# A change to a kernel

A Trainium2 kernel in Tile for eight cores. Each change is traced through the code before it is run; then its result is given, and at the end why.

## The inputs

From the reference program:

~~~python
kernel_name = 'mk_conv_seq_d1_conv_nchw256_86b073'
~~~

The reference program's inputs, by name, type and shape, before any split over the cores:

~~~text
x: bfloat16 [32, 256, 56, 56]
L0_conv_w1: bfloat16 [128, 128, 3, 3]
L0_conv_w2: bfloat16 [128, 128, 3, 3]
L0_conv_bn1_gamma: bfloat16 [128]
L0_conv_bn1_beta: bfloat16 [128]
L0_conv_bn1_mean: bfloat16 [128]
L0_conv_bn1_var: bfloat16 [128]
L0_conv_bn2_gamma: bfloat16 [128]
L0_conv_bn2_beta: bfloat16 [128]
L0_conv_bn2_mean: bfloat16 [128]
L0_conv_bn2_var: bfloat16 [128]
L0_conv_move0_bias: bfloat16 [128]
L0_conv_move1_bias: bfloat16 [128]
~~~

## The kernel

This version passes the check below.

~~~python
from concourse import mybir, bass
from concourse.libnrt import PhysicalAddress, logical_to_physical_core_id
from concourse.kernels.custom_comms.operand import get_peer_info
from concourse.masks import make_identity
BF = mybir.dt.bfloat16
F32 = mybir.dt.float32
OP = mybir.AluOpType
ACTF = mybir.ActivationFunctionType
EPS = 1e-5
NI = 4
HW = 56 * 56
CH = HW // 2
NCHUNK = 5 + 3 * NI
SLOTS = 4
ROWS = 7
G = 56 // ROWS
N = ROWS * 56
def input_shard_spec():
    return {}
def addr(arm, lg):
    return PhysicalAddress.from_phys(
        logical_to_physical_core_id(lg, arm.node_id_4), node_id=arm.node_id_4
    )
def kernel(tc, ins, outs):
    nc = tc.nc
    out = outs[0]
    x = ins["x"]
    ov = out.rearrange("(s k) (j f) h w -> k f j s (h w)", k=NI, f=4)
    pid = nc.sync.partition_id()
    root = pid == 0
    with (
        tc.sbuf_pool(name="const", bufs=1) as cst,
        tc.sbuf_pool(name="data", bufs=1) as dat,
        tc.sbuf_pool(name="work", bufs=3) as wk,
        tc.sbuf_pool(name="landp", bufs=SLOTS) as lp,
        tc.psum_pool(name="ps", bufs=5) as pp,
        tc.psum_pool(name="pss", bufs=1) as pss,
    ):
        A = [dat.tile([128, HW], BF, name=f"a{k}") for k in range(NI)]
        X2 = [[dat.tile([128, CH], BF, name=f"x2{k}{h}") for h in range(2)] for k in range(NI)]
        PU = [[dat.tile([128, CH], BF, name=f"pu{k}{h}") for h in range(2)] for k in range(NI // 2)]
        BA = [dat.tile([128, 58, 58], BF, name=f"ba{k}") for k in range(2)]
        BX = [dat.tile([128, 58, 58], BF, name=f"bx{k}") for k in range(2)]
        FA = dat.tile([128, HW], BF, name="fa")
        FX = dat.tile([128, CH], BF, name="fx")
        ident = cst.tile([128, 128], BF, name="ident")
        make_identity(nc, ident[:])
        prm = cst.tile([8, 128], BF, name="prm")
        prb = cst.tile([2, 128], BF, name="prb")
        pub = cst.tile([128, 2], BF, name="pub")
        w1r = cst.tile([128, 1152], BF, name="w1r")
        w2r = cst.tile([128, 1152], BF, name="w2r")
        xf = x.rearrange("b c h w -> b c (h w)")
        worker, feeder = pid != 0, pid == 1
        def own(k, lo, hi):
            return xf[bass.ds(pid * NI + k, 1), lo:hi, :].rearrange("o c f -> (o c) f")
        def half(h):
            return slice(CH * h, CH * h + CH)
        def load_pu(i, h):
            for b in range(2):
                nc.sync.dma_start(
                    out=PU[i][h][64 * b : 64 * b + 64, :], in_=own(2 * i + b, 192, 256)[:, half(h)]
                )
        def load_x2(k, **kw):
            for h in range(2):
                nc.sync.dma_start(out=X2[k][h][64:128, :], in_=own(k, 128, 192)[:, half(h)], **kw)
        def vec(n):
            return ins["L0_conv_" + n].rearrange("(o c) -> o c", o=1)
        bu0 = ins["L0_conv_move0_bias"].rearrange("(c o) -> c o", o=1)[64:128]
        bo1 = ins["L0_conv_move1_bias"].rearrange("(c t) -> c t", t=2)[:, 1:2]
        for h in range(2):
            nc.scalar.dma_start(out=pub[64 * h : 64 * h + 64, 0:1], in_=bu0)
            nc.scalar.dma_start(out=pub[64 * h : 64 * h + 64, 1:2], in_=bo1)
        for i, n in enumerate(["move0_bias", "move1_bias"]):
            nc.scalar.dma_start(out=prb[i : i + 1, :], in_=vec(n))
        for i, n in enumerate(["gamma", "beta", "mean", "var"]):
            nc.scalar.dma_start(out=prm[i : i + 1, :], in_=vec("bn1_" + n))
        for i, n in enumerate(["gamma", "beta", "mean", "var"]):
            nc.scalar.dma_start(out=prm[i + 4 : i + 5, :], in_=vec("bn2_" + n))
        load_pu(0, 0)
        nc.sync.dma_start(
            out=w1r[:], in_=ins["L0_conv_w1"].rearrange("o i h w -> o (i h w)")
        )
        for h in range(2):
            nc.sync.dma_start(out=A[0][:, half(h)], in_=own(0, 0, 128)[:, half(h)])
        load_pu(0, 1)
        load_x2(0)
        w2v = ins["L0_conv_w2"].rearrange("(j t) i h w -> t j (i h w)", t=2)
        for t in range(2):
            nc.sync.dma_start(out=w2r[64 * t : 64 * t + 64, :], in_=w2v[t])
        for h in range(2):
            load_pu(1, h)
        def bias_pu(i, h):
            p = PU[i][h][:]
            nc.vector.tensor_scalar(p, p, pubf[:, 0:1], pubf[:, 1:2], OP.add, OP.add)
        def bias_x2(k):
            for h in range(2):
                p = X2[k][h][64:128, :]
                nc.vector.tensor_scalar(p, p, b0x, None, OP.add)
        def border(t):
            nc.vector.memset(t[:, 0:1, :], 0.0)
            nc.vector.memset(t[:, 57:58, :], 0.0)
            nc.vector.memset(t[:, 1:57, 0:1], 0.0)
            nc.vector.memset(t[:, 1:57, 57:58], 0.0)
        pubf = cst.tile([128, 2], F32, name="pubf")
        nc.vector.tensor_copy(pubf[:], pub[:])
        border(BA[0])
        bias_pu(0, 0)
        def weights(wr, permute, nm):
            wb = cst.tile([128, 9, 128], BF, name="wb")
            wT = cst.tile([128, 9, 128], BF, name=f"wT{nm}")
            if permute:
                o = wb[:].rearrange("p k (t j) -> p k t j", t=2)
                i = wr[:].rearrange("p (j t k) -> p k t j", t=2, k=9)
                for k in range(9):
                    nc.vector.tensor_scalar(o[:, k], i[:, k], 0.0, 0.5, OP.is_ge, OP.subtract)
            else:
                i = wr[:].rearrange("p (c k) -> p k c", k=9)
                nc.vector.tensor_scalar(wb[:], i, 0.0, 0.5, OP.is_ge, OP.subtract)
            pt = pss.tile([128, 2, 8, 128], BF, name="pt")
            ptf = pt[:].rearrange("p a b c -> p (a b) c")
            for k in range(9):
                nc.tensor.transpose(ptf[:, k], wb[:, k], ident[:])
            nc.vector.tensor_copy(wT[:, 0:5], ptf[:, 0:5])
            nc.scalar.copy(wT[:, 5:9], ptf[:, 5:9])
            return wT
        def binarize(dst, src, r0, r1):
            nc.vector.tensor_scalar(
                dst[:, 1 + r0 : 1 + r1, 1:57],
                src.rearrange("p (h w) -> p h w", w=56),
                0.0, 0.5, OP.is_ge, OP.subtract,
            )
        w1T = weights(w1r, False, "1")
        def binarize_a(k, h):
            binarize(BA[k % 2], A[k][:, half(h)], 28 * h, 28 * h + 28)
        for h in range(2):
            binarize_a(0, h)
        pq = pss.tile([128, 6, 16], F32, name="pq")
        pr2 = prm[:].rearrange("r (j t) -> r t j", t=2)
        prb2 = prb[:].rearrange("r (j t) -> r t j", t=2)
        def columns(q, c0, rows, lo, hi):
            nc.tensor.matmul(
                pq[0:64, q, c0 : c0 + rows], lhsT=lo, rhs=ident[0:rows, 0:rows], start=True, stop=True
            )
            nc.tensor.matmul(
                pq[64:128, q, c0 : c0 + rows], lhsT=hi, rhs=ident[0:rows, 0:rows], start=True, stop=True
            )
        bl, bu, be, bo = prb[:, 0:64], prb[:, 64:128], prb2[:, 0], prb2[:, 1]
        for q, h in enumerate((bu, bo, bl, be)):
            columns(q, 0, 2, h, h)
        bv = cst.tile([128, 4, 2], F32, name="bv")
        nc.vector.tensor_copy(bv[:], pq[:, 0:4, 0:2])
        b0x, b1e = bv[64:128, 2, 0:1], bv[64:128, 3, 1:2]
        pq2 = pss.tile([128, 6, 16], F32, name="pq")
        pq = pq2
        columns(4, 0, 8, prm[:, 0:64], prm[:, 64:128])
        columns(5, 0, 8, pr2[:, 0], pr2[:, 1])
        pv = cst.tile([128, 2, 8], F32, name="pv")
        nc.vector.tensor_copy(pv[:], pq[:, 4:6, 0:8])
        def bn_vectors(q, base, nm):
            sd = cst.tile([128, 1], F32, name=f"sd{nm}")
            inv = cst.tile([128, 1], F32, name=f"inv{nm}")
            s = cst.tile([128, 1], F32, name=f"s{nm}")
            c = cst.tile([128, 1], F32, name=f"c{nm}")
            nc.vector.tensor_scalar(sd[:], pv[:, q, base + 3 : base + 4], EPS, None, OP.add)
            nc.scalar.activation(sd[:], sd[:], ACTF.Sqrt)
            nc.vector.reciprocal(sd[:], sd[:])
            nc.vector.tensor_tensor(inv[:], pv[:, q, base : base + 1], sd[:], OP.mult)
            nc.vector.tensor_scalar(s[:], inv[:], 4.0, None, OP.mult)
            nc.vector.tensor_tensor(c[:], pv[:, q, base + 2 : base + 3], inv[:], OP.mult)
            nc.vector.tensor_tensor(c[:], pv[:, q, base + 1 : base + 2], c[:], OP.subtract)
            return s, c
        s1, c1 = bn_vectors(0, 0, "1")
        s2, c2 = bn_vectors(1, 4, "2")
        hi1 = cst.tile([128, 1], F32, name="hi1")
        lo1 = cst.tile([128, 1], F32, name="lo1")
        nc.vector.memset(hi1[0:64], 1.0)
        nc.vector.memset(lo1[0:64], -1.0)
        nc.vector.tensor_scalar(hi1[64:128], b1e, 1.0, None, OP.add)
        nc.vector.tensor_scalar(lo1[64:128], b1e, -1.0, None, OP.add)
        nc.vector.tensor_tensor(c1[64:128], c1[64:128], b1e, OP.add)
        def conv(wT, src, g):
            ps = pp.tile([128, ROWS, 56], F32, name="ps")
            for k in range(9):
                dy, dx = divmod(k, 3)
                nc.tensor.matmul(
                    ps[:], lhsT=wT[:, k], rhs=src[:, ROWS * g + dy : ROWS * g + dy + ROWS, dx : dx + 56],
                    start=(k == 0), stop=(k == 8),
                )
            return ps
        gp = nc.gpsimd
        SYNC = mybir.DependencyInfo(mybir.DependencyClass.Sync, mybir.DependencyReason.DATA)
        def route(src, dst):
            i = get_peer_info(src, dst)
            return i.peer_pid, i.peer_routing_id, i.peer_dma_mask
        def arms():
            for arm in gp.switch_core_id(n=256):
                r = arm.logical % 8
                yield arm, r, [addr(arm, arm.logical - r + q) for q in range(8)]
        def signal(sem, local, arm, to, release):
            p, rid, mask = route(arm.pa, to)
            gp.remote_sem_update(sem, local, p, rid, mask & -mask, release=release)
        def transfer(dst, src, sem, local, arm, to):
            p, rid, mask = route(arm.pa, to)
            gp.remote_dma(dst, src, sem, local, p, rid, mask)
            return mask.bit_count()
        def top_up(sem, n):
            if n:
                gp.sem_inc(sem, n)
        slots = []
        ends = []
        def credit():
            i = len(slots)
            land = lp.tile([128, 7, CH], BF, name="land")
            cr = tc.alloc_semaphore(f"credit{i}")
            told = tc.alloc_semaphore(f"told{i}")
            slots.append((land, cr))
            ends.append((told, 7))
            now = tc.alloc_semaphore(f"now{i}")
            with tc.tile_critical(name=f"credit{i}", done={(now, 1): [land[:]]}):
                gp.clobber_nop([gp.lower_ap(land[:])])
                gp.sem_inc(now, 1)
                for arm, r, peers in arms():
                    if r == 0:
                        for q in range(1, 8):
                            signal(cr, told, arm, peers[q], [land[:]])
                    else:
                        top_up(told, 7)
        stores = []
        def store(land, parts):
            done = []
            for dst, src in parts:
                d = nc.sync.dma_start(out=dst, in_=src, cond=root)
                if len(stores) >= 2:
                    for e in stores[-2]:
                        tc.add_manual_dep(d.ins, e.ins.name, SYNC)
                done.append(d)
            stores.append(done)
        sent = [0]
        def send(tile, pieces, parts, credits=0):
            i = sent[0]
            sent[0] += 1
            while len(slots) < credits:
                credit()
            if i == len(slots):
                slots.append((lp.tile([128, 7, CH], BF, name="land"), None))
            land, cr = slots[i]
            got = tc.alloc_semaphore(f"got{i}")
            out_ = tc.alloc_semaphore(f"out{i}")
            n = len(pieces)
            ends.append((out_, 16 * n))
            issued = tc.alloc_semaphore(f"issued{i}")
            with tc.tile_critical(
                name=f"send{i}", done={(issued, 1): [land[:], tile[:]]}
            ):
                gp.clobber_nop([gp.lower_ap(land[:])])
                gp.keepalive_nop([gp.lower_ap(src) for _, _, src in pieces])
                for arm, r, peers in arms():
                    if r:
                        if cr is not None:
                            gp.wait_ge(cr, 1)
                        m = 0
                        for p0, p1, src in pieces:
                            w = src.shape[-1]
                            m += transfer(land[p0:p1, r - 1, 0:w], src, got, out_, arm, peers[0])
                        top_up(out_, 16 * n - m)
                        top_up(got, 80 * n)
                    else:
                        top_up(out_, 16 * n)
                gp.sem_inc(issued, 1)
            seen = tc.alloc_semaphore(f"seen{i}")
            with tc.tile_critical(name=f"arrived{i}", done={(seen, 1): [land[:]]}):
                nc.sync.clobber_nop([nc.sync.lower_ap(land[:])])
                nc.sync.wait_ge(got, 80 * n)
                nc.sync.sem_inc(seen, 1)
            store(land, parts(land))
        fsem = {}
        def feed(k):
            got, out_, done = (tc.alloc_semaphore(f"f{n}{k}") for n in ("got", "out", "issued"))
            fsem[k] = got, out_
            parts = [(A[k][:], FA[:])]
            parts += [(X2[k][h][64:128, :], FX[64 * h : 64 * h + 64, :]) for h in range(2)]
            with tc.tile_critical(
                name=f"feed{k}", done={(done, 1): [A[k][:], X2[k][0][:], X2[k][1][:], FA[:], FX[:]]}
            ):
                gp.clobber_nop([gp.lower_ap(d) for d, _ in parts])
                gp.keepalive_nop([gp.lower_ap(d) for _, d in parts])
                for arm, r, peers in arms():
                    if r == 1:
                        assert 48 == sum(transfer(d, f, got, out_, arm, peers[0]) for d, f in parts)
                    else:
                        top_up(out_, 48)
                    if r:
                        top_up(got, 48)
                gp.sem_inc(done, 1)
        def fed(k):
            seen = tc.alloc_semaphore(f"fed{k}")
            with tc.tile_critical(
                name=f"fed{k}", done={(seen, 1): [A[k][:], X2[k][0][:], X2[k][1][:]]}
            ):
                gp.clobber_nop([gp.lower_ap(t) for t in (A[k][:], X2[k][0][64:128, :], X2[k][1][64:128, :])])
                gp.wait_ge(fsem[k][0], 48)
                gp.sem_inc(seen, 1)
        def stage(k):
            if k > 1:
                free = tc.alloc_semaphore(f"free{k}")
                with tc.tile_critical(name=f"free{k}", done={(free, 1): [FA[:], FX[:]]}):
                    nc.sync.clobber_nop([nc.sync.lower_ap(t[:]) for t in (FA, FX)])
                    nc.sync.wait_ge(fsem[k - 1][1], 48)
                    nc.sync.sem_inc(free, 1)
            nc.sync.dma_start(out=FA[:], in_=xf[k, 0:128, :], cond=feeder)
            for h in range(2):
                nc.sync.dma_start(
                    out=FX[64 * h : 64 * h + 64, :], in_=xf[k, 128:192, half(h)], cond=feeder
                )
        def load(k):
            nc.sync.dma_start(out=A[k][:], in_=own(k, 0, 128), cond=worker)
            load_x2(k, cond=worker)
        def st(dst, src):
            nc.sync.dma_start(out=dst, in_=src, cond=root)
        def send_p(i, h, c0, c1_, credits=0):
            cs = slice(CH * h + c0, CH * h + c1_)
            def parts(land):
                return [
                    (ov[2 * i + b, 3][:, 1:, cs], land[64 * b : 64 * b + 64, :, 0 : c1_ - c0])
                    for b in range(2)
                ]
            send(PU[i][h], [(0, 128, PU[i][h][:, c0:c1_])], parts, credits)
        def own_p(i, h):
            for b in range(2):
                st(ov[2 * i + b, 3][:, 0, half(h)], PU[i][h][64 * b : 64 * b + 64, :])
        def send_q(k, credits):
            def parts(land):
                return [(ov[k, 1][:, 1:, half(h)], land[64 * h : 64 * h + 64]) for h in range(2)]
            a = A[k]
            send(a, [(64 * h, 64 * h + 64, a[64:128, half(h)]) for h in range(2)], parts, credits)
            st(ov[k, 1][:, 0, :], a[64:128, :])
        def send_r(k, h, credits):
            x2 = X2[k][h]
            def parts(land):
                return [(ov[k, 2 * q][:, 1:, half(h)], land[64 * q : 64 * q + 64]) for q in range(2)]
            send(x2, [(0, 128, x2[:])], parts, credits)
            for q in range(2):
                st(ov[k, 2 * q][:, 0, half(h)], x2[64 * q : 64 * q + 64, :])
        def evict(ps, s, c):
            t = wk.tile([128, N], F32, name="t")
            nc.scalar.activation(
                t[:], ps[:].rearrange("p h w -> p (h w)"), ACTF.Identity, bias=c[:], scale=s[:]
            )
            return t
        def conv1(k, mid=None):
            a, bx = A[k], BX[k % 2]
            for g in range(G):
                cs = slice(N * g, N * g + N)
                x2 = X2[k][g // (G // 2)][:, N * (g % (G // 2)) : N * (g % (G // 2)) + N]
                t = evict(conv(w1T, BA[k % 2], g), s1, c1)
                nc.vector.tensor_tensor(a[:, cs], t[:], a[:, cs], OP.add)
                nc.vector.tensor_scalar(x2[0:64], a[0:64, cs], 1.0, -1.0, OP.min, OP.max)
                nc.vector.tensor_scalar(
                    a[64:128, cs], a[64:128, cs], hi1[64:128], lo1[64:128], OP.min, OP.max
                )
                binarize(bx, x2, ROWS * g, ROWS * g + ROWS)
                if g == G // 2 and mid:
                    mid()
        def conv2(k, credits, mid=None):
            bx = BX[k % 2]
            for g in range(G):
                x2 = X2[k][g // (G // 2)][:, N * (g % (G // 2)) : N * (g % (G // 2)) + N]
                t = evict(conv(w2T, bx, g), s2, c2)
                nc.vector.tensor_tensor(x2, t[:], x2, OP.add)
                nc.vector.tensor_scalar(x2, x2, 1.0, -1.0, OP.min, OP.max)
                if g == G // 2 - 1:
                    send_r(k, 0, credits[0])
                if g == G // 2 and mid:
                    mid()
            send_r(k, 1, credits[1])
        def prepare(k):
            for h in range(2):
                binarize_a(k, h)
            bias_x2(k)
        with tc.manual_schedule():
            stage(1)
            load(1)
            send_p(0, 0, 0, CH // 2)
            own_p(0, 0)
            send_p(0, 0, CH // 2, CH)
            bias_pu(0, 1)
            for t in (BX[0], BA[1], BX[1]):
                border(t)
            bias_x2(0)
            send_p(0, 1, 0, CH)
            own_p(0, 1)
            feed(1)
            bias_pu(1, 0)
            send_p(1, 0, 0, CH)
            bias_pu(1, 1)
            own_p(1, 0)
            send_p(1, 1, 0, CH, 5)
            own_p(1, 1)
            stage(2)
            load(2)
            fed(1)
            conv1(0, lambda: prepare(1))
            w2T = weights(w2r, True, "2")
            send_q(0, 6)
            feed(2)
            conv1(1)
            send_q(1, 8)
            stage(3)
            load(3)
            fed(2)
            conv2(0, (9, 10), lambda: prepare(2))
            feed(3)
            conv1(2)
            send_q(2, 11)
            fed(3)
            conv2(1, (12, 13), lambda: prepare(3))
            conv1(3)
            send_q(3, 15)
            conv2(2, (16, 17))
            conv2(3, (17, 17))
            fin = tc.alloc_semaphore("fin")
            with tc.tile_critical(name="fin", done={(fin, 1): [FA[:], FX[:]]}):
                gp.keepalive_nop([gp.lower_ap(FA[:]), gp.lower_ap(FX[:])])
                for sem, n in ends + [(fsem[k][1], 48) for k in fsem]:
                    gp.wait_ge(sem, n)
                gp.sem_inc(fin, 1)
~~~

## The check

Each version is built for the chip and then run in the instruction-level simulator with its race detector on. The run must end, and the outputs must be finite and agree with the reference within bounds. A version can fail by a data race, a semaphore race, a deadlock, NaN or inf, wrong values, a read of memory that it has not written, or a refusal by the build. The simulator fills memory that was never written with NaN and refuses most reads of bytes that still belong to an earlier tile. Tile gives a tile its slot at its first write; tiles of one tag take their slots in the order in which the code first writes them, while other ready work may be reordered; a deadlock over slots is found when the kernel is built.

## Change 1, to the kernel above

~~~diff
--- before.py
+++ after.py
@@ -10,7 +10,7 @@
 NI = 4
 HW = 56 * 56
 CH = HW // 2
-NCHUNK = 5 + 3 * NI
+NCHUNK = 6 + 3 * NI
 SLOTS = 4
 ROWS = 7
 G = 56 // ROWS
@@ -52,44 +52,44 @@
         w2r = cst.tile([128, 1152], BF, name="w2r")
         xf = x.rearrange("b c h w -> b c (h w)")
         worker, feeder = pid != 0, pid == 1
-        def own(k, lo, hi):
-            return xf[bass.ds(pid * NI + k, 1), lo:hi, :].rearrange("o c f -> (o c) f")
+        apid = nc.scalar.partition_id()
+        def own(k, lo, hi, p=pid):
+            return xf[bass.ds(p * NI + k, 1), lo:hi, :].rearrange("o c f -> (o c) f")
         def half(h):
             return slice(CH * h, CH * h + CH)
-        def load_pu(i, h):
-            for b in range(2):
-                nc.sync.dma_start(
-                    out=PU[i][h][64 * b : 64 * b + 64, :], in_=own(2 * i + b, 192, 256)[:, half(h)]
-                )
-        def load_x2(k, **kw):
+        def load_pu(i, h, b, q=nc.sync, p=pid):
+            q.dma_start(
+                out=PU[i][h][64 * b : 64 * b + 64, :], in_=own(2 * i + b, 192, 256, p)[:, half(h)]
+            )
+        def load_x2(k, q=nc.sync, p=pid, **kw):
             for h in range(2):
-                nc.sync.dma_start(out=X2[k][h][64:128, :], in_=own(k, 128, 192)[:, half(h)], **kw)
+                q.dma_start(out=X2[k][h][64:128, :], in_=own(k, 128, 192, p)[:, half(h)], **kw)
         def vec(n):
             return ins["L0_conv_" + n].rearrange("(o c) -> o c", o=1)
         bu0 = ins["L0_conv_move0_bias"].rearrange("(c o) -> c o", o=1)[64:128]
         bo1 = ins["L0_conv_move1_bias"].rearrange("(c t) -> c t", t=2)[:, 1:2]
         for h in range(2):
-            nc.scalar.dma_start(out=pub[64 * h : 64 * h + 64, 0:1], in_=bu0)
-            nc.scalar.dma_start(out=pub[64 * h : 64 * h + 64, 1:2], in_=bo1)
+            nc.gpsimd.dma_start(out=pub[64 * h : 64 * h + 64, 0:1], in_=bu0)
+            nc.gpsimd.dma_start(out=pub[64 * h : 64 * h + 64, 1:2], in_=bo1)
+        load_pu(0, 0, 1, nc.scalar, apid)
         for i, n in enumerate(["move0_bias", "move1_bias"]):
             nc.scalar.dma_start(out=prb[i : i + 1, :], in_=vec(n))
         for i, n in enumerate(["gamma", "beta", "mean", "var"]):
             nc.scalar.dma_start(out=prm[i : i + 1, :], in_=vec("bn1_" + n))
+        load_x2(0, nc.scalar, apid)
         for i, n in enumerate(["gamma", "beta", "mean", "var"]):
             nc.scalar.dma_start(out=prm[i + 4 : i + 5, :], in_=vec("bn2_" + n))
-        load_pu(0, 0)
+        w2v = ins["L0_conv_w2"].rearrange("(j t) i h w -> t j (i h w)", t=2)
+        for t in range(2):
+            nc.scalar.dma_start(out=w2r[64 * t : 64 * t + 64, :], in_=w2v[t])
+        load_pu(0, 0, 0)
         nc.sync.dma_start(
             out=w1r[:], in_=ins["L0_conv_w1"].rearrange("o i h w -> o (i h w)")
         )
         for h in range(2):
             nc.sync.dma_start(out=A[0][:, half(h)], in_=own(0, 0, 128)[:, half(h)])
-        load_pu(0, 1)
-        load_x2(0)
-        w2v = ins["L0_conv_w2"].rearrange("(j t) i h w -> t j (i h w)", t=2)
-        for t in range(2):
-            nc.sync.dma_start(out=w2r[64 * t : 64 * t + 64, :], in_=w2v[t])
-        for h in range(2):
-            load_pu(1, h)
+        for b in range(2):
+            load_pu(0, 1, b)
         def bias_pu(i, h):
             p = PU[i][h][:]
             nc.vector.tensor_scalar(p, p, pubf[:, 0:1], pubf[:, 1:2], OP.add, OP.add)
@@ -380,10 +380,15 @@
             bias_x2(k)
         with tc.manual_schedule():
             stage(1)
+            own_p(0, 0)
+            for b in range(2):
+                load_pu(1, 0, b)
+            send_p(0, 0, 0, 392)
             load(1)
-            send_p(0, 0, 0, CH // 2)
-            own_p(0, 0)
-            send_p(0, 0, CH // 2, CH)
+            send_p(0, 0, 392, 784)
+            for b in range(2):
+                load_pu(1, 1, b)
+            send_p(0, 0, 784, CH)
             bias_pu(0, 1)
             for t in (BX[0], BA[1], BX[1]):
                 border(t)
@@ -392,33 +397,33 @@
             own_p(0, 1)
             feed(1)
             bias_pu(1, 0)
-            send_p(1, 0, 0, CH)
+            send_p(1, 0, 0, CH, 5)
             bias_pu(1, 1)
             own_p(1, 0)
-            send_p(1, 1, 0, CH, 5)
+            fed(1)
+            send_p(1, 1, 0, CH, 6)
             own_p(1, 1)
+            load(2)
             stage(2)
-            load(2)
-            fed(1)
-            conv1(0, lambda: prepare(1))
+            conv1(0)
             w2T = weights(w2r, True, "2")
-            send_q(0, 6)
+            send_q(0, 8)
             feed(2)
-            conv1(1)
-            send_q(1, 8)
+            load(3)
+            conv2(0, (9, 10), lambda: prepare(1))
             stage(3)
-            load(3)
             fed(2)
-            conv2(0, (9, 10), lambda: prepare(2))
+            conv1(1, lambda: prepare(2))
+            send_q(1, 11)
             feed(3)
             conv1(2)
-            send_q(2, 11)
+            send_q(2, 12)
             fed(3)
-            conv2(1, (12, 13), lambda: prepare(3))
+            conv2(1, (13, 14), lambda: prepare(3))
             conv1(3)
-            send_q(3, 15)
-            conv2(2, (16, 17))
-            conv2(3, (17, 17))
+            send_q(3, 16)
+            conv2(2, (17, 18))
+            conv2(3, (18, 18))
             fin = tc.alloc_semaphore("fin")
             with tc.tile_critical(name="fin", done={(fin, 1): [FA[:], FX[:]]}):
                 gp.keepalive_nop([gp.lower_ap(FA[:]), gp.lower_ap(FX[:])])
~~~

### Trace

**1. The diff, hunk by hunk.**
- `NCHUNK` goes from 17 to 18.
- `apid` is added, `own` takes a core id, and `load_pu` and `load_x2` take a queue and a core id. The half `b` of `load_pu` becomes an argument.
- The `pub` loads move to gpsimd. `PU[0][0]` half 1, `X2[0]` and `w2r` move to scalar. The `PU[1]` loads leave the prologue.
- The opening has `own_p(0, 0)` first, `PU[1]` loads between sends, and `PU[0][0]` sent in three pieces (392, 392, 784 columns).
- Middle: `fed(1)` moves before `send_p(1, 1)`, `load(2)` before `stage(2)`, `load(3)` before `conv2(0)`. `conv2(0)` moves before `conv1(1)`, the `prepare` calls shift, and credits are renumbered to 18.

**2. Chunk count.** Sends are 3 + 1 + 2 for P, 4 for Q and 8 for R, which is 18. `NCHUNK` has no other printed use. The indices are P 0..5, q0 = 6, r0 = 7, 8, q1 = 9, q2 = 10, r1 = 11, 12, q3 = 13, r2 = 14, 15, r3 = 16, 17. The final `(18, 18)` covers slots 0..17 exactly.

**3. New operands on scalar.** Is the row offset taken from a register of the issuing engine? `load_pu(0, 0, 1, nc.scalar, apid)` and `load_x2(0, nc.scalar, apid)` pass `apid = nc.scalar.partition_id()`. The sync calls keep `p=pid`. No call on scalar uses `cond`, whose values come from sync. `load(k)` keeps sync with `cond=worker`. Each load writes the same partitions as before: `64*b` for PU, and 64..127 for X2.

**4. `pub` on gpsimd.** Four `[64, 1]` bf16 copies from DRAM to SBUF; neither a cast nor a transpose is involved. The Trainium skill says a DMA from the GpSimd queue takes the software descriptor path, which is legal for plain copies. The reader `nc.vector.tensor_copy(pubf[:], pub[:])` is a tracked tile read, so Tile supplies the wait.

**5. First writers of moved data.** `bias_pu(1, 0)` reads `PU[1][0]`, whose two loads now follow `own_p(0, 0)` on sync. `bias_pu(1, 1)` reads `PU[1][1]`, loaded after the store of send 1. Both loads precede the bias in program order. Could sync stall before the second pair? It waits there for arrivals 0 and 1, which need only sends of `PU[0][0]`, biased in the prologue. There is no path from those back to `PU[1]`.

**6. Three pieces of `PU[0][0]`.** The destination columns are 0..391, 392..783 and 784..1567, without gap or overlap. Each send fills `land[0:128, r - 1, 0:w]`, and the store reads `0 : c1_ - c0`, which is the same w. Unwritten tail columns are not read. With n = 1 the counts stay 80 on `got` and 16 on `out_`, on fresh semaphores for each chunk. `own_p(0, 0)` only reads the tile after its bias, and no later line writes it.

**7. Slots and credits.** With four `land` slots, land i reuses that of land i - 4. Lands 0..3 carry no credit and are first uses. `send_p(1, 0, 0, CH, 5)` makes credit 4, which needs store 0. The next makes credit 5, needing store 1. `send_q(0, 8)` makes 6 and 7 before send 6, needing stores 2 and 3. Before send 7 comes credit 8 (store 4), and before send 8 credit 9 (store 5). Then 10 precedes send 9, 11 send 10, 12 send 11, 13 send 12. `send_q(3, 16)` makes 14 and 15 before send 13, needing stores 10 and 11. Before send 14 comes 16 (store 12), and before send 15 comes 17 (store 13). Every needed store is already emitted, so slot allocation has no cycle.

**8. `fed(1)` ahead of send 5.** Can root block in `fed(1)` while core 1 waits for root? Core 1 runs `feed(1)` after send 3, before its first credit wait. It needs FA and FX from `stage(1)`, first in the sync schedule, and `load(1)` for its clobber, which waits only for arrival 0. Root issues credit 4 before `fed(1)`. The cycle does not form.

**9. Later feeds.** Gpsimd order is credits 6 and 7, send 6, `feed(2)`, credit 8, send 7, credit 9, send 8, `fed(2)`, credit 10, send 9, `feed(3)`, credit 11, send 10, `fed(3)`. Root waits in `fed(2)` for core 1's `feed(2)`, which lies beyond send 6 and needs credit 6, already issued. Root waits in `fed(3)` for `feed(3)`, beyond core 1's send 9, which needs credit 9, also issued earlier. For sync, `stage(2)` waits on `fsem[1][1]` after `feed(1)`, and `stage(3)` on `fsem[2][1]` after `feed(2)`. Both feeds are earlier on gpsimd and need no later sync instruction.

**10. Does an early load collide with a feed?** `load(2)` and `load(3)` write on workers only. On root, `A[2]`, `A[3]` and the upper halves of `X2[2]` and `X2[3]` have no local access before `fed`, so a remote arrival meets no earlier user. On workers `feed(k)` does `clobber_nop` over the loaded tiles, so it follows the load. FA and FX are refilled only after `nc.sync.wait_ge(fsem[k - 1][1], 48)`.

**11. Buffers under the new compute order.** BA: `prepare(1)` fills `BA[1]` in `conv2(0)`, after `fed(1)` and before `conv1(1)`. `prepare(2)` fills `BA[0]` inside `conv1(1)`, after `conv1(0)` read it and after `fed(2)`. `prepare(3)` refills `BA[1]` inside `conv2(1)`, after `conv1(1)` and `fed(3)`. BX: `conv2(0)` reads `BX[0]` before `conv1(2)` rewrites it; `conv2(1)` reads `BX[1]` before `conv1(3)` does. `conv2(2)` and `conv2(3)` read the two newest. The `X2` bias precedes each `conv1(k)`. `w2T` is built before `conv2(0)`.

**12. Sent tiles.** `send_q(0)` follows all of `conv1(0)`, and no later line writes `A[0]`. `send_r(k, 0)` follows g = 3, the last group of half 0. `fin` waits for every `out_`, `told` and feed end. Semaphores allocated by name grow from 122 to 129. The Trainium skill gives 256 per core; the allocator's own reserve is not printed.

**13. Weighing.** No failing access, wait or count was found. The riskiest new access is the `BA[1]` fill from `A[1]` in `conv2(0)`, closed by `gp.wait_ge(fsem[k][0], 48)` in `fed(1)`, issued earlier. A residual risk is the semaphore pool or a builder rule out of sight. The forecast is a pass.

Verdict before the run: it passes the check (chance of passing: 86 in 100).

### Result

The version passed the check.

## Why change 1 passed

A near version read memory that it had not written, or went out of bounds:

~~~text
concourse.bass_interp.WorkerFailure: Worker process crashed during simulation: 1 (exit code 1)
Worker 1 raised RuntimeError: Attempt to read data for sbuf tensor a2_116 (id: 8) accessed memory that's uninitialized
~~~

From that version to this one:

~~~diff
--- before.py
+++ after.py
@@ -405,20 +405,20 @@
             own_p(1, 1)
             load(2)
+            stage(2)
             conv1(0)
             w2T = weights(w2r, True, "2")
             send_q(0, 8)
-            stage(2)
-            conv2(0, (9, 10), lambda: prepare(1))
             feed(2)
             load(3)
+            conv2(0, (9, 10), lambda: prepare(1))
+            stage(3)
+            fed(2)
             conv1(1, lambda: prepare(2))
             send_q(1, 11)
-            fed(2)
-            stage(3)
+            feed(3)
             conv1(2)
             send_q(2, 12)
-            feed(3)
+            fed(3)
             conv2(1, (13, 14), lambda: prepare(3))
-            fed(3)
             conv1(3)
             send_q(3, 16)
~~~

One place to break is an early binarize of a fed tile. On root, `load(k)` carries `cond=worker`, so only core 1's `feed(k)` fills `A[k]` there. Root learns of that arrival only through `gp.wait_ge(fsem[k][0], 48)` in `fed(k)`. That critical section names `A[k]` and both `X2[k]` tiles in its `done=`, so later uses of them follow the wait.

`prepare(2)` now runs inside `conv1(1)`, and `fed(2)` stands directly before that call. `fed(1)` stands before `conv2(0, (9, 10), lambda: prepare(1))`, and `fed(3)` before `conv2(1, (13, 14), lambda: prepare(3))`.

The near version shows what this prevents. It had `conv1(1, lambda: prepare(2))` first and `fed(2)` after `send_q(1, 11)`. `prepare(2)` calls `binarize_a`, which reads `A[2]` at a point where nothing makes root wait for the 48. The message names `a2_116`, read uninitialised; the tiles of `A` are made with `name=f"a{k}"`, so this is `A[2]`. The reader is root, since `load(2)` stands earlier and fills `A[2]` on every other core; the message names worker process 1, and no printed line ties that number to a core.

The same slip stood a second time there: `prepare(3)` came before `fed(3)` (not run, since the first read stopped the simulation). The rule comes from the code and the check: memory must be written before it is read.

The trace in hindsight. The forecast was right. Step 11 decided it: it places `prepare(2)` "after `fed(2)`" and `prepare(3)` after `fed(3)`, the two orders the near version had reversed. Step 13 names the same mechanism, for `A[1]` and `fed(1)`; the near run failed on `a2`. No step that bears on the verdict is false. Step 1 is loose where it puts the `PU[1]` loads between sends: the pair for `PU[1][0]` stands before the first send. The recounts hold: 18 chunks, pieces of 392, 392 and 784 columns, credits 4 to 17, and 129 named semaphores against 122. The result settles the doubt in steps 12 and 13 about the semaphore allocator's reserve and builder rules that are not printed: the build accepted the kernel. It settles nothing about a chip, which was not run.

To carry over. When compute is reordered around tiles that a peer core fills, check for each tile that the wait for its arrival is emitted before the first read, including reads hidden in a callback such as `prepare`, and check it on the core that has no local load.
